# A change to a kernel

A Trainium2 kernel in raw Bass. Each change is traced through the code before it is run; then its result is given, and at the end why.

## The inputs

From the reference program:

~~~python
kernel_name = 'mk_gps_d1_gnn_r8_49f28c'
~~~

The reference program's inputs, by name, type and shape:

~~~text
x: float32 [1250, 512]
src: int32 [40000]
dst: int32 [40000]
L0_gnn_W1: float32 [512, 1024]
L0_gnn_att_src1: float32 [8, 128]
L0_gnn_att_dst1: float32 [8, 128]
L0_gnn_b1: float32 [1024]
L0_gnn_W2: float32 [1024, 512]
L0_gnn_att_src2: float32 [8, 64]
L0_gnn_att_dst2: float32 [8, 64]
L0_gnn_b2: float32 [512]
L0_mix_w_qkv: float32 [512, 1536]
L0_mix_ln_gamma: float32 [512]
L0_mix_ln_beta: float32 [512]
L0_mix_w_out: float32 [512, 512]
L0_mix_b_out: float32 [512]
L0_ffn_router_w: float32 [64, 512]
L0_ffn_w1: float32 [256, 512]
L0_ffn_b1: float32 [256]
L0_ffn_w2: float32 [512, 256]
L0_ffn_b2: float32 [512]
~~~

## The kernel

This version passes the check below. Parts that the changes do not touch are left out, as marked.

~~~python
from contextlib import ExitStack
import concourse.bass as bass
from concourse import mybir
F32 = mybir.dt.float32
BF16 = mybir.dt.bfloat16
I32 = mybir.dt.int32
I16 = mybir.dt.int16
U16 = mybir.dt.uint16
U32 = mybir.dt.uint32
ALU = mybir.AluOpType
ACT = mybir.ActivationFunctionType
AX = mybir.AxisListType.X
R = 125
BANK = 512
# ... lines 15 to 20 left out
class Semaphores:
    def __init__(self, nc):
        self.nc, self.held, self.old = nc, [], []
# ... lines 24 to 29 stand in the diff
    def start_over(self):
        assert not self.old
        self.old, self.held = self.held, []
# ... lines 33 to 36 left out
class Shapes:
    def __init__(self, nc, x, src, w1, att, att2, w_out, router, ffn_w1):
        self.sems = Semaphores(nc)
        self.N, self.D = x.shape
        self.T = self.N // R
        self.E = src.shape[0]
        self.ET = self.E // R
        self.H, self.C1 = att.shape
# ... lines 45 to 55 left out
    def __init__(self, engine, sem, base=0):
        self.engine, self.sem, self.base, self.n = engine, sem, base, 0
# ... lines 58 to 74 left out
class Counting:
    G, BASE = 2, 16
    W = 28
    BEFORE = 13
    NB = 10
    TOFF = 2048
    def __init__(self, s, ctx, nc):
# ... lines 82 to 86 left out
        def sb(name, shape, dt=F32):
            return ctx.enter_context(nc.sbuf_tensor(name, shape, dt))
# ... lines 89 to 93 left out
        step = R // per + 1
        self.per, self.step = per, step
        self.pieces = []
        for k in range(s.ET):
            first = k // per * R + k % per * step - self.BEFORE
# ... lines 99 to 119 left out
def project(nc, s, cnt, src, dst, x, w1, wqkv, att_src1, att_dst1, w2, att_src2, att_dst2, arena, arena2, WQKV, QK, V, CT, ident,
            identb, adcol, w2att, h1_dram, rows_dram):
    T, KC, H, D, C1, C2, HC, N, ET = s.T, s.KC, s.H, s.D, s.C1, s.C2, s.HC, s.N, s.ET
    G, DIG, BASE, W, NB = cnt.G, cnt.DIG, cnt.BASE, cnt.W, cnt.NB
# ... lines 124 to 127 left out
    P2 = 2 * R
# ... lines 129 to 134 left out
    with ExitStack() as ctx:
        def sb(name, shape, dt=F32):
            return ctx.enter_context(nc.sbuf_tensor(name, shape, dt))
        def ps(name, shape, dt=F32):
            return ctx.enter_context(nc.psum_tensor(name, shape, dt))
        def sem(name):
            return s.sems.new(name)
# ... lines 142 to 157 left out
        W2 = [a.rearrange("p (k n) -> p k n", k=2) for a in w2_part]
# ... lines 159 to 161 left out
        rows = part(arena2, 7 * HC2, 2 * H, N)
        att1, watt = sb("att1_T", [128, 2 * H]), sb("w1_att", [128, KC, 2 * H])
        stat, mv = sb("ln_stat", [R, 2, 6]), sb("ln_mean_var", [R, 2, 2])
        rstd, var_eps, scratch = (sb(f"ln_{n}", [R, 2]) for n in ("rstd", "var_eps", "scratch"))
# ... lines 166 to 178 left out
        p_qk = [ps(f"p_qk{i}", [128, BANK]) for i in range(2)]
# ... lines 180 to 183 left out
        xn_ready, xT_done, xT_out, qk_done, qk_out, h1_done, h1_out, v_done, v_out = (sem(n) for n in (
# ... lines 185 to 259 left out
        def _(dve):
# ... lines 261 to 336 left out
            def verify():
# ... lines 338 to 342 left out
                dve.sem_inc(tally_ready, 1)
# ... lines 344 to 348 left out
            def second_attention(k):
# ... lines 350 to 356 left out
                if k % 2:
                    dve.sem_inc(w2_used, 1)
# ... lines 359 to 382 left out
        def _(act):
# ... lines 384 to 391 left out
            def keep_xT(t):
# ... lines 393 to 395 left out
                    act.wait_ge(row_done, u - 1)
                act.activation(xT[u % 2][:, :, i * R:(i + 1) * R], (p_v if t == 1 else p_xT)[:, 0:KC * R].rearrange("p (k r) -> p k r", k=KC),
# ... lines 398 to 405 stand in the diff
                    act.wait_ge(h1_stored[t % 2], 32 * (t // 2))
                act.activation(h1[t % 2][:, n * H // 2:(n + 1) * H // 2, 0:C1], p_h1[n][:, :].rearrange("p (h c) -> p h c", c=C1),
                               ACT.Copy).then_inc(h1_out, 1)
            def keep_v(t):
                act.wait_ge(v_done, t + 1)
                act.activation(V[:, t, :], p_v[0:R, :], ACT.Copy).then_inc(v_out, 1)
            def keep_row(u):
                act.wait_ge(row_done, u + 1)
                act.activation(rows[:, u * P2:(u + 1) * P2], p_qk[1][0:2 * H, 0:P2], ACT.Copy).then_inc(row_out, 1)
            def keep_w1t(h):
# ... lines 416 to 418 left out
                act.activation(w1t[h % 2], p_cnt[h % 2][:, 0:D], ACT.Copy).then_inc(w1t_out, 1)
# ... lines 420 to 425 left out
            for slot in range(SEGS * U):
# ... lines 427 to 446 left out
                if slot == 6:
                    act.wait_ge(watt_done, H)
                    act.activation(watt[:, :, :], p_att, ACT.Copy).then_inc(watt_out, 1)
# ... lines 450 to 455 left out
            act.activation(adcol[:, :, :], p_xT[0:R, 0:T * 2 * H].rearrange("p (t h) -> p t h", t=T), ACT.Copy).then_inc(col_out, 1)
            act.wait_ge(col_out, 1)
        @block.tensor
        def _(pe):
# ... lines 460 to 467 left out
            def qk(u, r):
# ... lines 469 to 583 left out
def general_path(nc, s, cnt, CT):
    T, ET, N = s.T, s.ET, s.N
    COLS = [(k * 4 * R, min(4 * R, (T - 4 * k) * R)) for k in range(3)]
    flag = cnt.wrong_i[0:1, 0:1]
    with ExitStack() as ctx:
        def sb(name, shape, dt=F32):
            return ctx.enter_context(nc.sbuf_tensor(name, shape, dt))
        sem = s.sems.new
# ... lines 592 to 595 left out
        first = sb("general_first", [R, T])
# ... lines 597 to 600 left out
        s.sems.begin_at(1, used, out)
        s.sems.clear_old()
# ... lines 603 to 608 left out
        def _(pool):
            def program():
# ... lines 611 to 616 left out
                pool.sem_inc(iotas, 1)
# ... lines 618 to 634 left out
        def _(dve):
            def program():
                dve.wait_ge(iotas, 1)
                with dve.Fori(0, T) as b:
                    dve.wait_ge(used, b * ET + 1)
                    dve.tensor_scalar(keyg[:, :], cnt.key3[:, :], first[:, ds(b, 1)], None, ALU.subtract).then_inc(key_ready, 1)
                    dve.wait_ge(key_ready, b + 1)
                    dve.sem_inc(begun, 1)
# ... lines 643 to 650 left out
                        ins = dve.tensor_copy(CT[:, 4 * k:4 * k + w // R, ds(b * R, R)],
                                              p[k][:, 0:w].rearrange("p (t r) -> p t r", r=R))
# ... lines 653 to 659 stand in the diff
    PAIRS = H // 2
    SCALE = float(C) ** -0.5
    P2 = 2 * R
    STEPS = T // 2
    JJ = T // 2
    UNITS = STEPS * PAIRS * JJ
    PER = PAIRS * JJ
    RING = 4
    HALF = T // 2
    RS = R + 1
    DOUBLE = UNITS // 2
# ... lines 671 to 677 stand in the diff
        def sb(name, shape, dt=F32):
            return ctx.enter_context(nc.sbuf_tensor(name, shape, dt))
        def ps(name, shape, dt=F32):
            return ctx.enter_context(nc.psum_tensor(name, shape, dt))
        sem = s.sems.new
        WO = weights[:, 0:KC * D].rearrange("p (k n) -> p k n", k=KC)
        WC = weights[:, KC * D:2 * KC * D].rearrange("p (k n) -> p k n", k=KC)
        at_w = 2 * KC * D
        bias = weights[0:R, at_w:at_w + D]
        xb = [weights[0:R, at_w + (1 + i) * D:at_w + (2 + i) * D] for i in range(2)]
        bout = weights[0:1, at_w + 3 * D:at_w + 4 * D]
        L = arena[0:R, :].rearrange("p (t n) -> p t n", t=T)
        a_src = L[:, 0:H, :]
        last = L[:, H:H + 2, :].rearrange("p a n -> p (a n)").bitcast(BF16)
# ... lines 692 to 696 left out
        at = [sb(f"relu_scores{i}", [R, 2, 2, P2]) for i in range(RING)]
        oT = [sb(f"mix_heads_T{i}", [128, PAIRS, P2]) for i in range(2)]
        bcolb = oT[1][:, :, 0:R]
# ... lines 700 to 706 stand in the diff
        p_mb = p_m[0:R, :].bitcast(BF16)
        (wo_loaded, w_loaded, g_ready, mean_done, wc_ready, bias_done, bias_out, s_done, relu_done, pv_done, o_out, back_done, stats_read,
         guess_ready, mix_chain) = (sem(f"mix_{n}") for n in (
             "w_out_loaded", "w_loaded", "w_gamma_ready", "mean_done", "w_centred", "bias_done", "bias_out", "scores_done", "relu_done", "pv_done",
             "heads_out", "heads_back", "stats_read", "root_guessed", "chain"))
        kept_stored, pair0_loaded = sem("w_centred_stored"), sem("h1_pair0_loaded")
        x_loaded, x_stored = ([sem(f"x_{n}{i}") for i in range(2)] for n in ("loaded_for_bias", "plus_bias_stored"))
        heads_stored = [sem(f"heads_stored{i}") for i in range(2)]
# ... lines 715 to 718 left out
            "see_done_1", "seen_1", "tiny_ready", "count_logs_ready", "shift_columns_ready_1", "shift_rows_done_1", "shift_rows_out_1",
            "shift_rows_stored_1", "shift_chain_1"))
# ... lines 721 to 733 stand in the diff
                sp.wait_ge(mask_ready, t + 1)
                by_rows(sp, mask_stored[t % 2], mask_dram[t * R:(t + 1) * R, :], mk[t % 2])
# ... lines 736 to 745 left out
            sp.dma_start(shift_dram.rearrange("h (q n) -> (h q) n", q=2), rows[:, :]).then_inc(shift_stored, 16)
            sp.wait_ge(shift_stored, 16)
            for h in range(2):
                sp.dma_start(shift_rows[h].rearrange("p q n -> p (q n)"), shift_dram[h:h + 1, :].to_broadcast([128, 2 * N]))\
                  .then_inc(shift_loaded[h], 16)
            for step in range(len(HEADS_AFTER), STEPS):
# ... lines 752 to 758 stand in the diff
        def _(pool):
            link = Chain(pool, pool_chain)
            link(pool.memset(tiny[:, :], 1.0e-30))
            link(pool.memset(minus_big[:, :], -BIG))
            pool.sem_inc(tiny_ready, 1)
# ... lines 764 to 776 left out
            pool.sem_inc(g_ready, 1)
            pool.wait_ge(bias_out, 1)
            for t in range(T + 1):
# ... lines 780 to 783 left out
                if t:
                    i = (t - 1) % 2
                    pool.wait_ge(x_loaded[i], 16 * ((t - 1) // 2 + 1))
# ... lines 787 to 796 stand in the diff
                act.wait_ge(pv_done, JJ * (q + 1))
                step, p = divmod(q, PAIRS)
                if step == 1 and p == 0:
                    act.wait_ge(bias_done, 1)
                if step >= 2 and p == 0:
                    act.wait_ge(back_done, 2 * (step - 1))
                    act.wait_ge(heads_stored[step % 2], 16 * (step // 2))
                act.activation(oT[step % 2][:, p, :], p_o[q % 2][:, 0:P2], ACT.Copy).then_inc(o_out, 1)
            def mask_part(t, half):
# ... lines 806 to 811 left out
                act.activation(mk[t % 2][:, half * HALF * R:(half + 1) * HALF * R].rearrange("p (t r) -> p t r", r=R),
                               p_mb[:, 0:HALF * RS].rearrange("p (t r) -> p t r", r=RS)[:, :, 0:R], ACT.Identity, scale=BIG,
                               bias=minus_big[:, 0:1]).then_inc(mask_ready if half else mask_half, 1)
            def log(t):
# ... lines 816 to 820 left out
                act.activation(L[:, t, :], CT[:, t, :], ACT.Ln, bias=tiny[:, 0:1]).then_inc(logs_ready, 1)
            for n in range(UNITS):
                for e in range(2):
                    act.wait_ge(s_done, 2 * n + e + 1)
                    if e == 0 and n >= RING:
                        act.wait_ge(pv_done, n - RING + 1)
                    act.activation(at[n % RING][:, e, :, :].rearrange("p j r -> p (j r)"), p_s[n % 2 * 2 + e][:, 0:2 * P2],
                                   ACT.Relu, scale=SCALE).then_inc(relu_done, 1)
                if n % JJ == 2 and n >= JJ:
                    heads_out(n // JJ - 1)
                if n % 2:
                    for t in range(T):
                        for half in range(2):
                            if 2 * (MASK_AT[t] + half) + 1 == n:
# ... lines 835 to 841 stand in the diff
            def centre():
                dve.wait_ge(mean_done, 1)
# ... lines 844 to 846 left out
            def keep_bias():
                dve.wait_ge(bias_done, 1)
                dve.tensor_copy(bias, p_y[0:R, :]).then_inc(bias_out, 1)
            def stats(t):
                dve.wait_ge(back_done, t + 1)
                mix(dve.bn_stats(stat[:, :], p_y[0:R, :]))
                dve.sem_inc(stats_read, 1)
                mix(dve.bn_aggr(mv[:, :], stat[:, :]))
                root_guess(dve, mix, rstd[:, t:t + 1], var_eps[:, t:t + 1], mv[:, 1:2])
                dve.sem_inc(guess_ready, 1)
# ... lines 857 to 863 left out
            def see(t, h):
# ... lines 865 to 871 left out
                dve.sem_inc(turns, 1)
                dve.tensor_tensor_reduce(out=junk[n % 2], in0=a_src[:, h, :], in1=mk[t % 2], scale=1.0, scalar=-3.0e38, op0=ALU.add,
                                         op1=ALU.max, accum_out=peaks[:, t, h:h + 1]).then_inc(see_done, 1)
            def shift_columns():
# ... lines 876 to 880 left out
                link(dve.scalar_tensor_tensor(cols[:, :, :, 1], b, SLOPE, nm[:, :, :], ALU.mult, ALU.add))
                dve.sem_inc(cols_ready, 1)
                dve.tensor_scalar(as8[0:R, :, :], a, 1.0 - SLOPE, None, ALU.mult)
                link(dve.tensor_scalar(as2[:, :, :], a, SLOPE, None, ALU.mult))
            def shift_part(k):
                t0, t1 = SHIFTS[k]
                dve.wait_ge(shift_rows_done, k + 1)
                dve.tensor_copy(rows[:, t0 * R:t1 * R], p_m[0:2 * H, 0:(t1 - t0) * R]).then_inc(shift_rows_out, 1)
# ... lines 889 to 894 stand in the diff
                        shift_part(k)
                for t in range(T - 2):
                    if BACK[t] == d:
                        stats(t)
# ... lines 899 to 904 stand in the diff
            clip(0)
            for t in range(T):
                for h in range(H):
                    if t + 1 < T:
                        if h == 0:
                            self_loops(t + 1)
                        elif h == 1:
# ... lines 912 to 921 left out
            dve.sem_inc(seen, 1)
            shift_columns()
# ... lines 924 to 929 stand in the diff
                p, jj = n // JJ % PAIRS, n % JJ
                step = n // PER
                if n >= 2:
                    pe.wait_ge(relu_done, 2 * n - 2)
# ... lines 934 to 941 stand in the diff
                q, jj = divmod(n, JJ)
                p = q % PAIRS
                pe.wait_ge(relu_done, 2 * n + 2)
                if jj == 0 and q >= 2:
                    pe.wait_ge(o_out, q - 1)
                for j in range(2):
                    for e in range(2):
                        last = pe.matmul(p_o[q % 2][e * C:(e + 1) * C, 0:P2], V[:, 2 * jj + j, (2 * p + e) * C:(2 * p + e + 1) * C],
                                         at[n % RING][:, e, j, :], start=jj == 0 and j == 0, stop=jj == JJ - 1 and j == 1)
                last.then_inc(pv_done, 1)
# ... lines 952 to 961 left out
            def heads_back(t):
                step, i = divmod(t, 2)
                pe.wait_ge(o_out, PAIRS * (step + 1))
# ... lines 965 to 991 left out
            for d in range(DOUBLE):
# ... lines 993 to 1008 left out
                for t in range(T - 2):
                    if BACK[t] == d:
# ... lines 1011 to 1016 stand in the diff
    W = C + 1
    BOTH = 2 * W <= BANK // 3
    OW = 2 * W if BOTH else W
    PB = BANK // OW
    NB = -(-T // PB)
    BY_DMA = (1, 3, 5, 7, 9)
    BY_VECTOR = tuple(j for j in range(T) if j not in BY_DMA)
    NV = len(BY_VECTOR)
    LA = 4
    banks = [(b * PB, min(T, (b + 1) * PB)) for b in range(NB)]
    with ExitStack() as ctx:
        def sb(name, shape, dt=F32):
            return ctx.enter_context(nc.sbuf_tensor(f"{name}_{layer}", shape, dt))
        def sem(name):
            return s.sems.new(f"{name}_{layer}")
        total, inv = sb("total", [R, T]), sb("inv_total", [R, T])
        p_o = [[ctx.enter_context(nc.psum_tensor(f"p_sums{i}{b}_{layer}", [128, BANK], F32)) for b in range(NB)] for i in range(2)]
        rows_loaded = [sem(f"rows_loaded{i}") for i in range(2)]
        added = {j: sem(f"log_count_added{j}") for j in BY_DMA}
        turns = sem("log_count_turns")
        exponents_ready, logits, weights, used, inv_ready, sums_out, evac_chain = (sem(n) for n in (
            "exponents_ready", "logits_ready", "weights_ready", "weights_used", "inv_total_ready", "sums_out",
            "evac_chain"))
# ... lines 1040 to 1049 stand in the diff
            turned, turned_out, last_loaded, late_done, late_out, late_stored = (sem(n) for n in (
                "ffn_weights_turned", "ffn_weights_out", "x_plus_mix_loaded", "late_rows_done", "late_rows_out", "late_rows_stored"))
            s.sems.begin_at(16, rows_loaded[0])
        s.sems.clear_old()
        block = ctx.enter_context(nc.Block())
        @block.sync
        def _(sp):
            def load(h, i):
                sp.dma_start(rows[i].rearrange("p q n -> p (q n)"), shift_dram[ds(h, 1), :].to_broadcast([128, 2 * N]))\
                  .then_inc(rows_loaded[i], 16)
            if first:
                by_rows(sp, h1_loaded, haug[:, 1, :, :].rearrange("p t w -> p (t w)"), h1_dram[1].rearrange("r t w -> r (t w)"))
                for u in range(1, PAIRS):
                    sp.wait_ge(exponents_ready, (2 * u - 1) * T)
# ... lines 1064 to 1069 stand in the diff
                sp.wait_ge(used, 3 * T)
                sp.dma_start(W2, w2.rearrange("(k p) n -> p k n", p=128)).then_inc(w2_loaded, 16)
                sp.wait_ge(w2_loaded, 16)
            else:
# ... lines 1074 to 1076 left out
                sp.dma_start(shift_dram.rearrange("h (q n) -> (h q) n", q=2)[2 * LOT:2 * H], late_rows[:, :]).then_inc(late_stored, 16)
                sp.wait_ge(late_stored, 16)
                with sp.Fori(1, PAIRS) as u:
                    for i in range(2):
                        sp.wait_ge(exponents_ready, (2 * u + i - 1) * T)
# ... lines 1082 to 1087 left out
                    sp.dma_start(f.b1c[:, :], ffn_b1.rearrange("(f p) -> p f", p=128)).then_inc(last_loaded, 16)
                sp.wait_ge(last_loaded, 32 * T + 48)
        @block.vector
# ... lines 1091 to 1103 stand in the diff
            def inverse_totals(h, i):
                link.at(h * LINKS)
# ... lines 1106 to 1108 left out
                for b, (d0, d1) in enumerate(banks):
                    sums = p_o[i][b][0:R, 0:(d1 - d0) * OW].rearrange("p (d w) -> p d w", w=OW)[:, :, own:own + W]
                    link(dve.tensor_scalar(total[:, d0:d1], sums[:, :, C], 1e-16, None, ALU.add))
                dve.reciprocal(inv[:, :], total[:, :]).then_inc(inv_ready, 1)
                assert link.n == LINKS
            def pair(u, first=False, last=False):
# ... lines 1115 to 1130 stand in the diff
            pair(PAIRS - 1, last=True)
# ... lines 1132 to 1147 stand in the diff
                act.activation(p[j][0:R, :], p[j][0:R, :], ACT.Exp, bias=as2[:, j, ds(h, 1)]).then_inc(weights, 1)
            def result(u, i, d):
                own = i * W if BOTH else 0
                b, at = d // PB, d % PB * OW + own
                act.wait_ge(inv_ready, 2 * u + i + 1)
                act.activation(result_of(u, i, d), p_o[i][b][0:R, at:at + C], ACT.Copy, scale=inv[:, d:d + 1]).then_inc(sums_out, 1)
# ... lines 1154 to 1160 stand in the diff
            if ffn:
                for n, to in enumerate(f.kept):
                    act.wait_ge(turned, n + 1)
                    b = p_o[n // NB][n % NB][0:128, :] if n else p_o[0][0][0:128, 0:to.shape[1]]
                    act.activation(to, b if n in (0, 3, 4) else b.rearrange("p (k c) -> p k c", c=128), ACT.Copy).then_inc(turned_out, 1)
                for b in range(NB - 1):
# ... lines 1167 to 1172 stand in the diff
            for d in range(T):
                result(PAIRS - 1, 1, d)
            act.wait_ge(sums_out, (H + 2) * T)
        @block.tensor
        def _(pe):
            def head(u, i, values_of):
                h = 2 * u + i
                pe.wait_ge(sums_out, (h + 1) * T)
                for j in range(T):
                    pe.wait_ge(weights, h * T + j + 1)
# ... lines 1183 to 1209 left out
def second_scores(nc, s, h1, b1, w2att, hT, ident, adcol, rows, rows_dram, masks, mask_dram,
                  heads_dram, heads, rstd, var_eps, scratch):
    T, H, N, C1, HC = s.T, s.H, s.N, s.C1, s.HC
# ... lines 1213 to 1216 left out
    with ExitStack() as ctx:
# ... lines 1218 to 1223 left out
        loaded, T_done, T_vec, T_act, row_done, part_out, row_out, col_done, col_out, stored = (s.sems.new(f"second_{n}") for n in (
# ... lines 1225 to 1311 left out
def second_layer(nc, s, rows_dram, masks, mask_dram, peaks, a_src, w2_sb, hT, haug, f, router_w, ffn_w1, ffn_w2, heads_dram, wc_dram,
                 mix_dram, heads_room, y_room, room, rows_room, rstd, adcol, as8, as2, cols, z, nm, ident, shift_dram, shift_rows):
    T, H, N, C2, K, D = s.T, s.H, s.N, s.C2, s.HC // 128, s.D
    D2 = H * C2
    KC = s.KC
    LOT = H // 2
    RING = 3
    LOT_AT = 6
    PRODUCTS_BEFORE = {t: (2 * t - 2, 2 * t - 1) for t in range(1, T // 2 + 1)}
    STEPS = T // 2
    columns = haug.rearrange("p a t (e w) -> p t a e w", e=2)
    CB = [(4 * b, min(4 * b + 4, T)) for b in range(3)]
    with ExitStack() as ctx:
        sem = s.sems.new
        junk = [ctx.enter_context(nc.sbuf_tensor(f"see_2_junk{i}", [R, N], BF16)) for i in range(2)]
        WC = ctx.enter_context(nc.sbuf_tensor("mix_w_centred", [128, KC, D], F32))
        rows = rows_room[0:2 * LOT, :]
        oT = [part[:, 0:KC * 2 * R].rearrange("p (k r) -> p k r", k=KC) for part in (heads_room, room)]
# ... lines 1330 to 1439 left out
        def _(pe):
            def product(t):
                step, i = divmod(t, 2)
# ... lines 1443 to 1473 left out
class FfnTiles:
    def __init__(self, s, raw, spare):
        D, KC, NE, F = s.D, s.KC, s.NE, s.F
# ... lines 1477 to 1481 left out
    def transposed(self, s, sb, mix_room):
        D, KC, NE, F, KF = s.D, s.KC, s.NE, s.F, self.KF
# ... lines 1484 to 1495 left out
def residual_and_ffn(nc, s, x1, f, ident, arena, work, out):
    T, D, KC, N, NE, F = s.T, s.D, s.KC, s.N, s.NE, s.F
# ... lines 1498 to 1500 left out
    RING = 4
    WARM_UP, BETWEEN = 20, 16
    mix = f.mix
    with ExitStack() as ctx:
        def sb(name, shape, dt=F32):
            return ctx.enter_context(nc.sbuf_tensor(f"ffn_{name}", shape, dt))
        def ps(name, shape, dt=F32):
            return ctx.enter_context(nc.psum_tensor(f"p_ffn_{name}", shape, dt))
        def sem(name):
            return s.sems.new(f"ffn_{name}")
# ... lines 1511 to 1513 left out
        logits, probs, sel, one = (arena[0:R, at + i * T * NE:at + (i + 1) * T * NE].rearrange("p (t n) -> p t n", t=T) for i in range(4))
        selb = arena[0:R, at + 4 * T * NE:at + 4 * T * NE + T * NE // 2].bitcast(BF16).rearrange("p (t n) -> p t n", t=T)
        rows = [work[0:R, i * D:(i + 1) * D] for i in range(2 * RING + 3)]
# ... lines 1517 to 1519 left out
        rstd, var_eps, scratch, shift = (sb(n, [R, T]) for n in ("rstd", "var_eps", "scratch", "shift"))
# ... lines 1521 to 1527 left out
        p_l = ps("logits", [128, BANK])
# ... lines 1529 to 1564 left out
        def _(pe):
# ... lines 1566 to 1596 left out
            def positions():
# ... lines 1598 to 1600 left out
                for b, (t0, t1) in enumerate(((0, 8), (8, T))):
                    to = p_x[b][0:R, 0:(t1 - t0) * NE].rearrange("p (t n) -> p t n", n=NE)
                    pe.matmul(to, upper[:, :], selb[:, t0:t1, :], start=True, stop=False, skip_group_check=True)
                    for e in range(t1 - 1):
                        first = max(e + 1, t0)
# ... lines 1606 to 1637 left out
        def _(act):
# ... lines 1639 to 1655 left out
            def tiles(g):
# ... lines 1657 to 1768 left out
def gps_layer(nc, a, out):
    s = Shapes(nc, a["x"], a["src"], a["L0_gnn_W1"], a["L0_gnn_att_src1"], a["L0_gnn_att_src2"], a["L0_mix_w_out"],
               a["L0_ffn_router_w"], a["L0_ffn_w1"])
    N, D, T, H = s.N, s.D, s.T, s.H
    def scratch(name, shape, dt=F32):
# ... lines 1774 to 1777 left out
    h1_dram = scratch("h1_rows", [H // 2, R, T, 2 * W1A])
    shift_rows = scratch("shift_rows", [H, 2 * N])
    heads_dram, wc_dram = scratch("mix_heads", [T // 2, 128, s.KC, 2 * R]), scratch("mix_w", [128, s.KC, D])
    with ExitStack() as ctx:
        def sb(name, shape, dt=F32):
            return ctx.enter_context(nc.sbuf_tensor(name, shape, dt))
        ident, identb = sb("ident", [128, 128]), sb("ident_bf16", [128, 128], BF16)
        adcol1, adcol2 = sb("att1_columns", [R, T, 2 * H]), sb("att2_columns", [R, T, 2 * H])
        w2att = sb("w2_att", [128, s.HC // 128, 2 * H])
        weights = sb("weights_x1", [128, s.KC * 3 * D])
        w2_sb = weights[:, 0:s.HC // 128 * H * s.C2].rearrange("p (k n) -> p k n", k=s.HC // 128)
        x1 = weights[0:R, 0:T * D].rearrange("p (t n) -> p t n", t=T)
        counts_work = sb("counts_then_work", [128, T * N // 2])
        CT = counts_work[0:R, :].bitcast(U16).rearrange("p (t n) -> p t n", t=T)
        peaks = sb("largest_a_src", [R, T, H])
        mix_rstd, mix_var_eps, mix_scratch = (sb(f"mix_{n}", [R, T]) for n in ("rstd", "var_eps", "scratch"))
# ... lines 1794 to 1803 stand in the diff
                            a["L0_gnn_att_dst1"], a["L0_gnn_W2"], a["L0_gnn_att_src2"], a["L0_gnn_att_dst2"], arena, arena2, weights,
                            QK, V, CT, ident, identb, adcol1, w2att, h1_dram, rows1)
# ... lines 1806 to 1823 stand in the diff
                s.sems.start_over()
                with nc.sbuf_tensor("h2", [R, H // 2, T, 2 * W2A], F32) as h2, ExitStack() as late:
                    def late_sb(name, shape, dt=F32):
                        return late.enter_context(nc.sbuf_tensor(name, shape, dt))
                    cols, z, nm = late_sb("shift_columns_2", [R, T, H, 2]), late_sb("peak_score_2", [R, T, H]), late_sb("neg_max_2", [R, T, H])
                    f = FfnTiles(s, arena2[:, 2 * N:4 * N], weights[:, T * D:])
                    with nc.sbuf_tensor("last_masks", [R, 2, N], BF16) as last_masks:
# ... lines 1831 to 1834 left out
                    s.sems.start_over()
# ... lines 1836 to 1856 left out
~~~

## The check

Each version is built for the chip and then run in the instruction-level simulator with its race detector on. The run must end, and the outputs must be finite and agree with the reference within bounds. A version can fail by a data race, a semaphore race, a deadlock, NaN or inf, wrong values, a read of memory that it has not written, or a refusal by the build. The simulator fills memory that was never written with NaN and refuses most reads of bytes that still belong to an earlier tile.

## Change 1, to the kernel above

~~~diff
--- before.py
+++ after.py
@@ -24,6 +24,8 @@
     def new(self, name):
         self.held.append(self.nc.alloc_semaphore(name))
         return self.held[-1]
+    def keep(self, name):
+        return self.nc.alloc_semaphore(name)
     def begin_at(self, value, *sems):
         for sem in sems:
             self.nc.gpsimd.sem_inc(sem, value)
@@ -398,8 +400,9 @@
                                ACT.Copy).then_inc(xT_out, 1)
             def keep_qk(u, r):
                 act.wait_ge(qk_done, 4 * u + r + 1)
-                act.activation(QK[:, 2 * r:2 * r + 2, u * P2:(u + 1) * P2],
-                               p_qk[r % 2][:, 0:2 * P2].rearrange("p (m n) -> p m n", m=2), ACT.Copy).then_inc(qk_out, 1)
+                for j in range(2):
+                    last = act.activation(QK[2 * r + j][:, u * P2:(u + 1) * P2], p_qk[r % 2][:, j * P2:(j + 1) * P2], ACT.Copy)
+                last.then_inc(qk_out, 1)
             def keep_h1(t, n):
                 act.wait_ge(h1_done, 2 * t + n + 1)
                 if n == 0 and t >= 2:
@@ -653,7 +656,7 @@
                     ins.then_inc(out, 1)
             guarded(dve, flag, program)
 def attend(nc, s, x, gamma, beta, w_out, b_out, QK, V, CT, weights, arena, ident, identb, rows_dram, mask_dram, oT_dram, wc_dram,
-           x_bias_dram, h1_dram, pair0, peaks, adcol, as8, as2, shift_dram, shift_rows, rstd, var_eps, scratch):
+           x_bias_dram, h1_dram, pair0, peaks, adcol, as8, as2, shift_dram, shift_rows, rstd, var_eps, scratch, last_heads, opened):
     T, KC, H, D, N = s.T, s.KC, s.H, s.D, s.N
     M = 2 * D // 128
     C = D // H
@@ -671,7 +674,7 @@
     MASK_AT = [0] + [7 * t // 2 + 3 for t in range(1, T)]
     BACK = [DOUBLE // STEPS * (t // 2) + (12, 17)[t % 2] for t in range(T - 2)]
     SHIFTS, SHIFT_AT = ((0, 4), (4, 8), (8, T)), 40
-    LOGS = [UNITS - 2 * T + 2 * t for t in range(T)]
+    LOGS = [UNITS - 2 * T + 7 * t // 4 for t in range(T)]
     SLOT = [(16 * d) // 7 - 9 for d in range(DOUBLE)]
     HEADS_AFTER = {3: 0, 6: 1, 9: 2}
     with ExitStack() as ctx:
@@ -700,7 +703,8 @@
         stat, mv = sb("mix_stat", [R, 6]), sb("mix_mv", [R, 2])
         z = sb("peak_score_1", [R, T, H])
         nm, cols = sb("neg_max_1", [R, T, H]), sb("shift_columns_1", [R, T, H, 2])
-        rows, tiny, minus_big = shift_rows[1][0:2 * H, 0, :], sb("tiny", [R, 1]), sb("minus_big", [R, 1])
+        small = sb("tiny_and_minus_big", [R, 2])
+        rows, tiny, minus_big = shift_rows[1][0:2 * H, 0, :], *(small[:, i:i + 1] for i in range(2))
         p_s = [ps(f"p_scores{i}", [R, BANK]) for i in range(4)]
         p_o = [ps(f"p_heads{i}", [128, BANK]) for i in range(2)]
         p_y, p_m = ps("p_mix_out", [128, BANK]), ps("p_mask", [128, BANK])
@@ -721,13 +725,15 @@
         shift_loaded = [sem(f"shift_rows_loaded_1{i}") for i in range(2)]
         src_loaded = [sem(f"a_src1_loaded{h}") for h in range(H)]
         mask_stored = [sem(f"mask_stored{i}") for i in range(2)]
+        first_made, first_added = ({j: sem(f"first_{n}{j}") for j in of} for n, of in (("exponents", opened.MADE), ("log_counts", opened.ADDED + opened.BY_DMA)))
+        logs_scaled, first_weights = sem("count_logs_scaled"), sem("first_weights")
         s.sems.clear_old()
         block = ctx.enter_context(nc.Block())
         @block.sync
         def _(sp):
             def store_heads(step):
                 sp.wait_ge(o_out, PAIRS * (step + 1))
-                sp.dma_start(oT_dram[step], oT[step % 2][:, :, :]).then_inc(heads_stored[step % 2], 16)
+                sp.dma_start(oT_dram[step], oT[step % 2][:, :, :]).then_inc(heads_stored[step % 2] if step < STEPS - 1 else last_heads, 16)
             for h in range(H):
                 sp.dma_start(arena[:, h * N:(h + 1) * N], rows_dram[h:h + 1, :].to_broadcast([128, N])).then_inc(src_loaded[h], 16)
             for t in range(T):
@@ -752,7 +758,7 @@
                 store_heads(step)
             sp.wait_ge(pair0_loaded, 32)
             for i in range(2):
-                sp.wait_ge(heads_stored[i], 16 * len(range(i, STEPS, 2)))
+                sp.wait_ge(heads_stored[i], 16 * len(range(i, STEPS - 1, 2)))
                 sp.wait_ge(mask_stored[i], 32 * (T // 2))
                 sp.wait_ge(shift_loaded[i], 16)
         @block.gpsimd
@@ -787,10 +793,17 @@
                     link(pool.tensor_tensor(xb[i], xb[i], bias, ALU.add))
                     pool.dma_start(x_bias_dram[(t - 1) * R:t * R, :], xb[i]).then_inc(x_stored[i], 16)
             for t in range(T - 2):
+                if t == T - 3:
+                    for j in opened.BY_DMA:
+                        pool.wait_ge(first_made[j], 1)
+                        pool.wait_ge(logs_scaled, j + 1)
+                        pool.dma_start(QK[j][0:R, :], L[:, j, :], accum_op=ALU.add).then_inc(first_added[j], 16)
                 pool.wait_ge(guess_ready, t + 1)
                 newton(pool, link, rstd[:, t:t + 1], var_eps[:, t:t + 1], scratch[:, t:t + 1])
             for i in range(2):
                 pool.wait_ge(x_stored[i], 16 * (T // 2))
+            for j in opened.BY_DMA:
+                pool.wait_ge(first_added[j], 16)
         @block.scalar
         def _(act):
             def heads_out(q):
@@ -835,7 +848,10 @@
                                 mask_part(t, half)
                 if n in LOGS:
                     log(LOGS.index(n))
-            heads_out(UNITS // JJ - 1)
+            for j in opened.WEIGHTS:
+                act.wait_ge(first_added[j], 1)
+                act.activation(QK[j][0:R, :], QK[j][0:R, :], ACT.Exp, bias=as2[:, j, 0:1]).then_inc(first_weights, 1)
+            act.wait_ge(first_weights, len(opened.WEIGHTS))
         @block.vector
         def _(dve):
             mix, count = Chain(dve, mix_chain), Chain(dve, count_chain)
@@ -889,6 +905,15 @@
             def scale_log(t):
                 dve.wait_ge(logs_ready, t + 1)
                 count(dve.scalar_tensor_tensor(L[:, t, :], L[:, t, :], BIG, L[:, t, :], ALU.mult, ALU.min))
+                dve.sem_inc(logs_scaled, 1)
+            def first_exponents(j):
+                dve.wait_ge(shift_loaded[0], 16)
+                dve.wait_ge(s_done, 2 * (UNITS - PER + opened.FREE_AFTER[j] * JJ))
+                dve.scalar_tensor_tensor(QK[j], shift_rows[0][:, 0, :], as8[:, j, 0:1], shift_rows[0][:, 1, :], ALU.add, ALU.max)\
+                   .then_inc(first_made[j], 1)
+            def first_log_counts(j):
+                dve.wait_ge(first_made[j], 1)
+                dve.tensor_tensor(QK[j][0:R, :], QK[j][0:R, :], L[:, j, :], ALU.add).then_inc(first_added[j], 1)
             def at_step(d):
                 for k in range(len(SHIFTS)):
                     if SHIFT_AT + k == d:
@@ -899,6 +924,10 @@
                 for t in range(T):
                     if LOGS[t] // 2 + 1 == d:
                         scale_log(t)
+                for j in opened.MADE_AT.get(d, ()):
+                    first_exponents(j)
+                for j in opened.ADDED_AT.get(d, ()):
+                    first_log_counts(j)
             self_loops(0)
             dve.memset(arena[96:128, H * N:T * N], 0.0)
             count(dve.memset(as8[96:128, :, :], 0.0))
@@ -924,6 +953,10 @@
             for d in range(DOUBLE + 2):
                 if d >= DOUBLE or SLOT[d] >= T * H:
                     at_step(d)
+            q = UNITS // JJ - 1
+            dve.wait_ge(pv_done, UNITS)
+            dve.tensor_copy(oT[(STEPS - 1) % 2][:, PAIRS - 1, :], p_o[q % 2][:, 0:P2]).then_inc(o_out, 1)
+            dve.wait_ge(o_out, q + 1)
         @block.tensor
         def _(pe):
             def scores(n):
@@ -934,8 +967,8 @@
                 for j in range(2):
                     for e in range(2):
                         last = pe.matmul(p_s[n % 2 * 2 + e][:, j * P2:(j + 1) * P2],
-                                         QK[e * C:(e + 1) * C, M // 2 + p, (2 * jj + j) * R:(2 * jj + j + 1) * R],
-                                         QK[e * C:(e + 1) * C, p, step * P2:(step + 1) * P2], start=True, stop=True)
+                                         QK[M // 2 + p][e * C:(e + 1) * C, (2 * jj + j) * R:(2 * jj + j + 1) * R],
+                                         QK[p][e * C:(e + 1) * C, step * P2:(step + 1) * P2], start=True, stop=True)
                         if j:
                             last.then_inc(s_done, 1)
             def values(n):
@@ -1011,6 +1044,10 @@
                         heads_back(t)
             for n in (UNITS - 2, UNITS - 1):
                 values(n)
+class Opened:
+    MADE, ADDED, WEIGHTS, BY_DMA = (0, 1, 2, 4), (0, 2, 4), (0,), (1,)
+    MADE_AT, ADDED_AT = {44: (0, 4), 46: (1,), 48: (2,)}, {45: (0,), 47: (4,), 49: (2,)}
+    FREE_AFTER = {0: 1, 4: 1, 1: 2, 2: 3}
 def gat_sums(nc, s, layer, C, haug, result_of, as8, as2, shift_dram, logs, p, rows, first=None, ffn=None):
     T, N, H = s.T, s.N, s.H
     PAIRS = H // 2
@@ -1040,10 +1077,14 @@
         s.sems.begin_at(T, used)
         s.sems.begin_at(2 * T, sums_out)
         if first:
-            h1_dram, pair0, w2, W2 = first
+            h1_dram, pair0, w2, W2, last_heads, opened = first
             h1_loaded, w2_loaded = sem("h1_loaded"), sem("w2_loaded")
             s.sems.begin_at(16, *rows_loaded)
+            READY = 3
+            assert opened.MADE[:READY] == tuple(range(READY))
+            EARLY = opened.BY_DMA
         else:
+            READY, EARLY = 0, ()
             mix_dram, gnn_bias, ffn_b1, ffn_b2, f, ident, cols = ffn
             late_rows = sb("late_shift_rows", [H, N])
             LOT = H // 2
@@ -1064,6 +1105,8 @@
                     load(2 * u, 0)
                     if u + 1 < PAIRS:
                         sp.wait_ge(h1_loaded, 32 * u)
+                        if u + 2 == PAIRS:
+                            sp.wait_ge(last_heads, 16)
                         by_rows(sp, h1_loaded, haug[:, u + 1, :, :].rearrange("p t w -> p (t w)"), h1_dram[u + 1].rearrange("r t w -> r (t w)"))
                     sp.wait_ge(exponents_ready, 2 * u * T)
                     load(2 * u + 1, 1)
@@ -1091,13 +1134,13 @@
         def _(dve):
             link = Chain(dve, evac_chain)
             LINKS = NB
-            def exponents(u, i, j):
+            def exponents(u, i, j, made=1):
                 h = 2 * u + i
                 if j == 0:
                     dve.wait_ge(rows_loaded[i], 16 * (u + 1))
                 dve.wait_ge(used, h * T + j + 1)
                 dve.scalar_tensor_tensor(p[j], rows[i][:, 0, :], as8[:, j, ds(h, 1)], rows[i][:, 1, :], ALU.add, ALU.max)\
-                   .then_inc(exponents_ready, 1)
+                   .then_inc(exponents_ready, made)
             def plus_log_count(h, j):
                 dve.wait_ge(exponents_ready, h * T + j + 1)
                 dve.tensor_tensor(p[j][0:R, :], p[j][0:R, :], logs[0:R, j, :], ALU.add).then_inc(logits, 1)
@@ -1115,16 +1158,21 @@
                 for i in range(2):
                     h = 2 * u + i
                     for j in range(T):
-                        if j + LA < T:
+                        if first and i == 0 and READY and j + LA in opened.MADE:
+                            pass
+                        elif j + LA < T:
                             exponents(u, i, j + LA)
                         elif not (last and i == 1):
                             exponents(u + i, 1 - i, j + LA - T)
-                        if j in BY_VECTOR:
+                        if j in BY_VECTOR and not (first and i == 0 and READY and j in opened.ADDED):
                             plus_log_count(h, j)
                         if j == 4 and not (first and i == 0):
                             inverse_totals(h - 1, 1 - i)
-            for j in range(LA):
-                exponents(0, 0, j)
+            if READY:
+                dve.sem_inc(exponents_ready, READY)
+                dve.sem_inc(logits, len(opened.ADDED))
+            for j in range(READY, LA):
+                exponents(0, 0, j, 1 + (READY > 0 and j + 1 in opened.MADE))
             pair(0, first=True)
             with dve.Fori(1, PAIRS - 1) as u:
                 pair(u)
@@ -1132,16 +1180,25 @@
             inverse_totals(H - 1, 1)
         @block.gpsimd
         def _(pool):
-            with pool.Fori(0, PAIRS) as u:
+            def pair(u, first=False):
                 for i in range(2):
                     for j in BY_DMA:
+                        if first and i == 0 and j in EARLY:
+                            continue
                         pool.wait_ge(exponents_ready, (2 * u + i) * T + j + 1)
                         pool.sem_inc(turns, 1)
                         pool.dma_start(p[j], logs[:, j, :], accum_op=ALU.add).then_inc(added[j], 16)
+            if READY:
+                pair(0, first=True)
+            with pool.Fori(1 if READY else 0, PAIRS) as u:
+                pair(u)
         @block.scalar
         def _(act):
-            def exp(h, j):
-                if j in BY_DMA:
+            def exp(h, j, first=False):
+                if j in EARLY:
+                    if not first:
+                        act.wait_ge(added[j], 16 * h)
+                elif j in BY_DMA:
                     act.wait_ge(added[j], 16 * (h + 1))
                 else:
                     act.wait_ge(logits, h * NV + BY_VECTOR.index(j) + 1)
@@ -1154,7 +1211,8 @@
             def pair(u, first=False):
                 for i in range(2):
                     for j in range(T):
-                        exp(2 * u + i, j)
+                        if not (first and i == 0 and READY and j in opened.WEIGHTS):
+                            exp(2 * u + i, j, first and i == 0)
                         if j >= T // 2 and not (first and i == 0):
                             for d in (2 * j - T, 2 * j - T + 1):
                                 result(u - 1 + i, 1 - i, d)
@@ -1167,6 +1225,8 @@
                     act.wait_ge(late_done, b + 1)
                     t0, t1 = 4 * b, min(4 * b + 4, T)
                     act.activation(late_rows[:, t0 * R:t1 * R], p_o[1][b + 1][0:2 * LOT, 0:(t1 - t0) * R], ACT.Copy).then_inc(late_out, 1)
+            if READY:
+                act.sem_inc(weights, len(opened.WEIGHTS))
             pair(0, first=True)
             with act.Fori(1, PAIRS) as u:
                 pair(u)
@@ -1794,10 +1854,15 @@
         pair0 = weights[0:R, 0:T * 2 * W1A].rearrange("p (t w) -> p t w", t=T)
         as8, as2 = sb("a_src_times_rest", [128, T, H]), sb("a_src_times_slope", [R, T, H])
         with nc.sbuf_tensor("weights_then_logs", [128, T * N], F32) as arena, \
-                nc.sbuf_tensor("weights_then_shift_rows", [128, 4 * N], F32) as arena2:
+                nc.sbuf_tensor("weights_then_shift_rows", [128, 4 * N], F32) as arena2, \
+                nc.sbuf_tensor("work", [128, T // 2 * N], F32) as work:
             logs = arena[:, :].rearrange("p (t n) -> p t n", t=T)
             rows = [arena2[:, i * 2 * N:(i + 1) * 2 * N].rearrange("p (q n) -> p q n", q=2) for i in range(2)]
-            with nc.sbuf_tensor("qk", [128, 2 * D // 128, N], F32) as QK, nc.sbuf_tensor("v", [R, T, D], F32) as V:
+            HALF = T // 2
+            tiles = [work[:, j * N:(j + 1) * N] for j in range(HALF)] + [counts_work[:, j * N:(j + 1) * N] for j in range(HALF)]
+            QKT = 2 * D // 128
+            with nc.sbuf_tensor("k_rest", [128, (QKT - HALF) * N], F32) as k_rest, nc.sbuf_tensor("v", [R, T, D], F32) as V:
+                QK = tiles[0:HALF] + [k_rest[:, j * N:(j + 1) * N] for j in range(QKT - HALF)]
                 with ExitStack() as counting:
                     cnt = Counting(s, counting, nc)
                     project(nc, s, cnt, a["src"], a["dst"], a["x"], a["L0_gnn_W1"], a["L0_mix_w_qkv"], a["L0_gnn_att_src1"],
@@ -1806,18 +1871,17 @@
                     s.sems.start_over()
                     general_path(nc, s, cnt, CT)
                 s.sems.start_over()
+                last_heads, opened = s.sems.keep("last_heads_stored"), Opened()
                 attend(nc, s, a["x"], a["L0_mix_ln_gamma"], a["L0_mix_ln_beta"], a["L0_mix_w_out"], a["L0_mix_b_out"], QK, V, CT, weights, arena,
                        ident, identb, rows1, mask, heads_dram, wc_dram, mix, h1_dram, pair0.rearrange("p t w -> p (t w)"), peaks,
-                       adcol1, as8, as2, shift_rows, rows, mix_rstd, mix_var_eps, mix_scratch)
-            with nc.sbuf_tensor("work", [128, T * N // 2], F32) as work, nc.sbuf_tensor("masks_then_mix_rows", [128, T * D], F32) as masks_mix:
-                HALF = T // 2
-                tiles = [work[:, j * N:(j + 1) * N] for j in range(HALF)] + [counts_work[:, j * N:(j + 1) * N] for j in range(HALF)]
+                       adcol1, as8, as2, shift_rows, rows, mix_rstd, mix_var_eps, mix_scratch, last_heads, opened)
+            with nc.sbuf_tensor("masks_then_mix_rows", [128, T * D], F32) as masks_mix:
                 hT, spare = tiles[0:s.HC // 128], tiles[s.HC // 128:]
                 masks = [masks_mix[0:R, :].bitcast(BF16)[:, t * N:(t + 1) * N] for t in range(T - 2)]
                 with nc.sbuf_tensor("h1", [R, H // 2, T, 2 * W1A], F32) as h1:
                     gat_sums(nc, s, 1, s.C1, h1,
                              lambda u, i, d: h1[:, ds(u, 1), d, i * W1A:i * W1A + s.C1].rearrange("p a c -> p (a c)"),
-                             as8, as2, shift_rows, logs, tiles, rows, (h1_dram, pair0, a["L0_gnn_W2"], w2_sb))
+                             as8, as2, shift_rows, logs, tiles, rows, (h1_dram, pair0, a["L0_gnn_W2"], w2_sb, last_heads, opened))
                     s.sems.start_over()
                     second_scores(nc, s, h1, a["L0_gnn_b1"], w2att, hT, ident, adcol2, spare[0], rows2, masks, mask, heads_dram, spare[1], mix_rstd,
                                   mix_var_eps, mix_scratch)
~~~

### Trace

1. The hunks, in order.
- `keep`: a semaphore outside `held`.
- `keep_qk`: two activations into `QK[2*r+j]`.
- `attend`: new arguments; `LOGS` denser; `tiny` and `minus_big` share `small`; new `first_made`, `first_added`, `logs_scaled`, `first_weights`.
- sync: the last heads store increments `last_heads`, and its end wait goes.
- gpsimd: an accumulate DMA into `QK[1]`. scalar: the last `heads_out` is removed and an Exp on `QK[0]` added. vector: `first_exponents`, `first_log_counts`, and the last heads copy.
- `scores`: list indexing. `Opened`: tables.
- `gat_sums`: starting counts, skips, and a wait on `last_heads`.
- `gps_layer`: `work` is allocated earlier; `QK` is five tiles of `work` and three of `k_rest`.

2. Sizes. `p_h1[n]` holds 512 columns as H/2 heads of C1, and `spare[1]` needs two tiles beyond HC/128. These fit H=8, C1=128, T=10, D=512, N=1250. Then PAIRS=4, JJ=5, STEPS=5, PER=20, UNITS=100, DOUBLE=50, QKT=8, HALF=5. Q is in `QK[0..3]`, K in `QK[4..7]`. Space: the old qk took 40000 B; `work` 25000 B plus `k_rest` 15000 B is 40000 B.

3. `keep_qk`: r=3, j=1 gives `QK[7]`, columns `j*P2` = 250..499 of the bank, as the old rearrangement gave. Only the second activation increments. Does the first escape? The Trainium skill (PSUM page) calls the ScalarE queue strict FIFO, so the second's completion covers it.

4. May `first_exponents` overwrite Q and K? It waits `s_done >= 2*(80 + FREE_AFTER*5)`: 170 for tiles 0 and 4, 180 for 1, 190 for 2. Each unit adds two, on its j=1 matmuls. Units 80..84 are the last step's pair 0, the last readers of `QK[0]` and `QK[4]`; 85..89 of `QK[1]`; 90..94 of `QK[2]`. All fit. Tile 3 is left to the next phase.

5. Its inputs. `shift_rows[0]` is covered by `shift_loaded[0] >= 16`. `as8[0:R]` is written without an increment, but the linked write of `as2` follows on the same engine; partitions 125..127 come from the chained memset. The body of `Chain` is left out; existing uses such as `link(...)` then `pool.sem_inc(tiny_ready, 1)` show it waits after the instruction. All 128 partitions of each tile are written, as `exponents` does.

6. The logs. `LOGS` becomes 80, 81, 83, 85, 87, 88, 90, 92, 94, 95: all distinct. `scale_log` runs at d = 41, 41, 42, 43, 44, 45, 46, 47, 48, 48. `first_log_counts` runs for 0 at 45, 4 at 47, 2 at 49, each after its log and its exponents (44, 44, 48). The DMA for tile 1 waits `first_made[1]` (d=46) and `logs_scaled >= 2`, increments in t order, so row 1 is scaled. The first lines of `log` are left out; the last mask part is at n=71, before 80.

7. Deadlock? The vector engine at d=44 needs scores through unit 84; at d=48 through unit 94 and log 9, at n=95. The tensor engine needs `relu_done` and `o_out`, neither waiting for the new vector work; `stats(7)` is at d=47, and no printed tensor wait needs a later one. The shift parts end at d=42, so the sync DMA of rows can run before d=44. The pool queue holds its DMA until d=46, then takes `guess_ready` 8; no printed wait of `attend` outside the pool depends on that DMA. The scalar Exp comes after its loop and needs d=45. No cycle.

8. Last heads on the vector engine: q=19, `p_o[1]`, `oT[0][:, 3, :]`. The removed `heads_out(19)` had only the `pv_done` wait for p=3, kept as `pv_done >= 100`. Is the old content of `oT[0]` (step 2) done with? `values` of q=19 waited `o_out >= 18`; scalar's q=16 had waited `back_done >= 6` and `heads_stored[0] >= 32`. The order passes through the tensor engine. Scalar's q=18 uses `p_o[0]`, another bank, so no collision.

9. `o_out` now has two incrementing engines. Can a wait pass on the wrong increment? Tensor waits stop at 18, all met before q=19 starts; sync's earlier waits are at most 16. The vector increment happens after 18 are in. Only the waits for 20 remain, and they need q=18 and q=19 both. It closes by count.

10. `store_heads(4)` may outlive the block while reading `oT[0]`. `heads_stored[i]` end waits become 32 each, matching steps 0, 2 and 1, 3. Who reuses those bytes? From the end of `work`: old layout 15000 + 20480 = 35480, then `at` 16000, so `oT[0]` starts at 51480 plus whatever lines 692 to 696 allocate. New layout: masks 20480, then `h1` in slices of 10·2·W1A·4. With W1A=129 the slice is 10320, so `haug[3]` spans 51440..61760 and slice 2 ends at 51440, below `oT[0]`. `total` starts at 61760.

11. Sync waits `last_heads >= 16` at u=2, before loading `haug[3]`, the slice that covers `oT[0]` when the hidden allocations are at most 6280 B. `last` has room for exactly four bf16 rows of N, which may hold masks and junk; the definitions are left out, so that margin is not proven. Scalar writes slice 3 only in the last pair, after its loaded rows are used. `heads_dram` is read in a later block, after this wait.

12. End of `attend` otherwise: pool waits `first_added[1] >= 16`; scalar waits `first_weights`; vector waits `o_out >= 20`, issued after the log counts on its in-order queue. All handed-over tiles are complete.

13. `gat_sums` counts, head 0. `exponents_ready`: 3, then +2 at j=3 gives 5, covering tile 4. j=0 in `pair` skips tile 4; tiles 5..9 bring it to 10. Head 1 goes on at 11. `logits`: 3 for (0, 2, 4), then 6 and 8 bring it to 5 = NV. `weights`: 1 by `sem_inc`, nine by Exps, 10.

14. `added[1]` skips head 0, so head h has 16·h in total: the wait is `16 * h` for h≥1 and none for h=0. Pool at j=3 waits 4, met only by 5, after tile 3 is made. `turns` loses one increment; no printed wait uses it. Layer 2: READY=0 and EARLY=() short-circuit every use of `opened`, and `1 + False` is 1.

15. `last_heads` is allocated after `start_over` while the old ones are still held, and never cleared; it is used once, from zero. Operands: a SWDGE accumulate SBUF to SBUF is allowed (the Trainium skill's DMA page gives accumulate to GpSimd); the PSUM copy on VectorE to SBUF is legal.

16. Weighing. No printed line gives a certain fault. The riskiest access is the heads store left in flight past its block, closed by `sp.wait_ge(last_heads, 16)` before `haug[3]`. What remains is the hidden allocation size and the two-engine increments on `o_out`. The forecast is that the version passes; a data race over `oT[0]` would be the first alternative.

Verdict before the run: it passes the check (chance of passing: 77 in 100).

### Result

The version passed the check.

## Why change 1 passed

A near version read memory that it had not written, or went out of bounds:

~~~text
RuntimeError: Attempt to read data for sbuf tensor work (id: 83) accessed memory that's potentially conflicting with
  - qk (line 1857, 
~~~

From that version to this one (the hunks that bear on the fault; 13 others are left out):

~~~diff
--- before.py
+++ after.py
@@ -908,9 +910,9 @@
                 dve.wait_ge(shift_loaded[0], 16)
                 dve.wait_ge(s_done, 2 * (UNITS - PER + opened.FREE_AFTER[j] * JJ))
-                dve.scalar_tensor_tensor(QK[:, j, :], shift_rows[0][:, 0, :], as8[:, j, 0:1], shift_rows[0][:, 1, :], ALU.add, ALU.max)\
+                dve.scalar_tensor_tensor(QK[j], shift_rows[0][:, 0, :], as8[:, j, 0:1], shift_rows[0][:, 1, :], ALU.add, ALU.max)\
                    .then_inc(first_made[j], 1)
             def first_log_counts(j):
                 dve.wait_ge(first_made[j], 1)
-                dve.tensor_tensor(QK[0:R, j, :], QK[0:R, j, :], L[:, j, :], ALU.add).then_inc(first_added[j], 1)
+                dve.tensor_tensor(QK[j][0:R, :], QK[j][0:R, :], L[:, j, :], ALU.add).then_inc(first_added[j], 1)
             def at_step(d):
                 for k in range(len(SHIFTS)):
@@ -1852,8 +1855,13 @@
         as8, as2 = sb("a_src_times_rest", [128, T, H]), sb("a_src_times_slope", [R, T, H])
         with nc.sbuf_tensor("weights_then_logs", [128, T * N], F32) as arena, \
-                nc.sbuf_tensor("weights_then_shift_rows", [128, 4 * N], F32) as arena2:
+                nc.sbuf_tensor("weights_then_shift_rows", [128, 4 * N], F32) as arena2, \
+                nc.sbuf_tensor("work", [128, T // 2 * N], F32) as work:
             logs = arena[:, :].rearrange("p (t n) -> p t n", t=T)
             rows = [arena2[:, i * 2 * N:(i + 1) * 2 * N].rearrange("p (q n) -> p q n", q=2) for i in range(2)]
-            with nc.sbuf_tensor("qk", [128, 2 * D // 128, N], F32) as QK, nc.sbuf_tensor("v", [R, T, D], F32) as V:
+            HALF = T // 2
+            tiles = [work[:, j * N:(j + 1) * N] for j in range(HALF)] + [counts_work[:, j * N:(j + 1) * N] for j in range(HALF)]
+            QKT = 2 * D // 128
+            with nc.sbuf_tensor("k_rest", [128, (QKT - HALF) * N], F32) as k_rest, nc.sbuf_tensor("v", [R, T, D], F32) as V:
+                QK = tiles[0:HALF] + [k_rest[:, j * N:(j + 1) * N] for j in range(QKT - HALF)]
                 with ExitStack() as counting:
                     cnt = Counting(s, counting, nc)
@@ -1868,7 +1876,5 @@
                        ident, identb, rows1, mask, heads_dram, wc_dram, mix, h1_dram, pair0.rearrange("p t w -> p (t w)"), peaks,
                        adcol1, as8, as2, shift_rows, rows, mix_rstd, mix_var_eps, mix_scratch, last_heads, opened)
-            with nc.sbuf_tensor("work", [128, T * N // 2], F32) as work, nc.sbuf_tensor("masks_then_mix_rows", [128, T * D], F32) as masks_mix:
-                HALF = T // 2
-                tiles = [work[:, j * N:(j + 1) * N] for j in range(HALF)] + [counts_work[:, j * N:(j + 1) * N] for j in range(HALF)]
+            with nc.sbuf_tensor("masks_then_mix_rows", [128, T * D], F32) as masks_mix:
                 hT, spare = tiles[0:s.HC // 128], tiles[s.HC // 128:]
                 masks = [masks_mix[0:R, :].bitcast(BF16)[:, t * N:(t + 1) * N] for t in range(T - 2)]
~~~

The easiest place to break is the hand-over of tiles from `attend` to `gat_sums`. `first_exponents` fills `QK[j]` for 0, 1, 2 and 4, and head 0 of the next phase takes them as `p[j]` without making them again.

In the near version those writes went to the tensor `qk`, while `work` was allocated only after `qk` had been freed. Its message says a read of `work` "accessed memory that's potentially conflicting with" `qk`. The rule comes from the message and the check's own statement: most reads of bytes written under an earlier tensor's name as another tensor are refused, even at the same address. The message does not name the instruction; likely it is the first read of a handed-over tile.

The passing version opens `nc.sbuf_tensor("work", [128, T // 2 * N], F32) as work` outside both phases and sets `QK = tiles[0:HALF] + [...]`. Writer and reader now use one tensor, and tile 4 still lies in it, since HALF is 5. By the printed allocations tile j lies at `j * N` in both layouts, so the near version's fault looks like one of the checker; no chip run shows it.

Contents are kept by `dve.wait_ge(s_done, 2 * (UNITS - PER + opened.FREE_AFTER[j] * JJ))`: 170 for tiles 0 and 4, 180 for 1, 190 for 2, each past the tile's last score read.

The trace in hindsight. The forecast was right. Steps 4 and 13 carried most of it: the thresholds 170, 180, 190 recount, and so do 3 then 5 for `exponents_ready`. Step 2 used the new layout only for space, 25000 + 15000 = 40000 bytes, and step 12 called the tiles complete; neither asked under which tensor's name they are written and read, which is what the near version got wrong. The pass settles, for the simulator, the doubt of step 9 about two engines on `o_out` and that of step 11 about room before `haug[3]`. Step 10 rested on a guessed W1A of 129 and on left-out allocations, step 7 partly on unprinted waits, and step 5 on the unseen body of `Chain`.

To carry over. When a phase starts filling buffers that the next phase reads, check that both use the same live tensor, not merely the same address, and that each tile's last old reader is waited for before the first new write.
